# A change to a kernel

A Trainium2 kernel in raw Bass. Each change is traced through the code before it is run; then its result is given, and at the end why.

## The inputs

The reference program's inputs, by name, type and shape:

~~~text
x: float32 [64, 64, 256]
ctx_512: float32 [64, 64, 64]
L0_attn_Wq: float32 [16, 256, 16]
L0_attn_bq: float32 [16, 16]
L0_attn_Wk: float32 [4, 256, 16]
L0_attn_bk: float32 [4, 16]
L0_attn_Wv: float32 [4, 256, 16]
L0_attn_bv: float32 [4, 16]
L0_xattn_Wc: float32 [256, 256]
L0_xattn_bc: float32 [256]
L0_ffn_gate_weight: float32 [64, 256]
L0_ffn_Wg: float32 [64, 176, 256]
L0_ffn_Wu: float32 [64, 176, 256]
L0_ffn_Wd: float32 [64, 256, 176]
L0_ffn_Sg: float32 [352, 256]
L0_ffn_Su: float32 [352, 256]
L0_ffn_Sd: float32 [256, 352]
~~~

## The kernel

This version passes the check below. Parts that the changes do not touch are left out, as marked.

~~~python
import concourse.bass as bass
from concourse import mybir
from contextlib import ExitStack
F32 = mybir.dt.float32
BF16 = mybir.dt.bfloat16
I32 = mybir.dt.int32
U32 = mybir.dt.uint32
ALU = mybir.AluOpType
ACT = mybir.ActivationFunctionType
AX = mybir.AxisListType
B, S, E = 64, 64, 256
H, G, D = 16, 4, 16
NT = B * S // 128
GT = 4
NG = NT // GT
GB = 2 * GT
TOK = 128 * GT
HH = H // 2
HQ = H // 4
ZROW = (B * S + 96) * E // (128 * NG)
NZ = 262
FIRST, LAST = -12, 2 * NT + 10
# ... lines 23 to 32 left out
EB = 8
NOKEY = float(2 ** 20)
def due(value):
    return not isinstance(value, int) or value > 0
def ready(eng, value):
    return value if isinstance(value, int) else eng.to_reg(value)
def first(i):
    return isinstance(i, int) and i == 0
def before(i):
    return None if first(i) else i - 1
def unrolled(body, n):
    for i in range(n):
        body(i, i < n - 1)
def steps(eng, body, apart=1, n=NG):
    for i in range(apart):
        body(i, True)
    with eng.Fori(apart, n - 1) as i:
        body(i, True)
    body(n - 1, False)
class Ring:
    def __init__(self, uses):
        self.uses = uses
        self.at = {name: j for j, (name, _) in enumerate(uses)}
    def bank(self, name):
        return self.at[name] % NR
    def filled(self, name):
        return self.at[name] + 1
    def saved(self, name):
        j = self.at[name]
        who = self.uses[j][1]
        return who, sum(w == who for _, w in self.uses[:j + 1])
    def emptied(self, name):
# ... lines 65 to 72 stand in the diff
    return NG <= g < 2 * NG
def crossed(m):
    return NT <= m < 2 * NT
def routed(g):
    return NG <= g < 2 * NG
def ring_uses():
    uses = []
    for m in range(FIRST, LAST):
        if crossed(m - 2):
            uses.append((("OT", m - 2), "act"))
        if 0 <= m < 2 * NT:
            uses += [(("TP0", m), "act"), (("TP1", m), "act")]
        if crossed(m - 2):
            uses.append((("WC", m - 2), "dve"))
        if m % 4 == 1:
            if is_self((m + 7) // 4):
                uses.append((("XT0", (m + 7) // 4), "act"))
            if is_self((m + 3) // 4):
                uses.append((("Q1", (m + 3) // 4), "act"))
            if is_cross((m + 3) // 4):
                uses.append((("XT1", (m + 3) // 4), "act"))
            if routed((m - 9) // 4):
                uses.append((("LT", (m - 9) // 4), "dve"))
            if routed((m - 13) // 4):
                uses.append((("WP", (m - 13) // 4), "dve"))
        elif m % 4 == 2:
            if is_self((m + 6) // 4):
                uses.append((("XT1", (m + 6) // 4), "act"))
            if is_self((m + 2) // 4):
                uses.append((("VT", (m + 2) // 4), "act"))
        elif m % 4 == 3:
            if 0 <= (m + 5) // 4 < 2 * NG:
# ... lines 105 to 115 left out
def attention_phase(nc, ctx, mem, w):
    def sem(name):
        return ctx.enter_context(nc.semaphore(f"a_{name}"))
    X, ident, ident_bf, mask, half_pow, zeros = (mem[k] for k in ("X", "ident", "ident_bf", "mask", "half_pow", "zeros"))
    xh, xhT, qT, kT, kbd, vT, vbd, ET, E_, mx, mv, st, rstd, nmr, rc, att, oT = (
        mem[k] for k in ("xh", "xhT", "qT", "kT", "kbd", "vT", "vbd", "ET", "E", "mx", "amv", "ast", "arstd", "nmr",
                         "rc", "att", "oT"))
    Sc, O, banks = mem["Sc"], mem["O"], mem["ring"]
    xnT, WK, gate, desc, logT, lg, m4, r4, sc, gs, gs2, g8, gm, tmp, tmp2, t8, wa, rmv, rst, rrstd, rnmr = (
        mem[k] for k in ("xnT", "WK", "gate", "desc", "logT", "lg", "m4", "r4", "sc", "gs", "gs2", "g8", "gm", "tmp",
# ... lines 126 to 140 left out
    s_sc = sem("scores")
    s_mx = sem("score_max")
    s_sub = sem("score_shift")
    s_exp = sem("exp")
    s_pv = sem("pv")
# ... lines 146 to 156 left out
    s_rrs = sem("route_rstd")
    s_xn = sem("route_ln_out")
    s_row = [sem(f"rows_stored{k}") for k in range(2)]
    s_wst = [sem(f"weights_stored{k}") for k in range(2)]
    s_kept = sem("kept_scores")
    s_scaled = sem("scaled_scores")
    s_m4 = sem("logit_max")
    s_ex = sem("logit_exp")
    s_sm = sem("softmax_step")
    s_g8 = sem("groups_sorted")
    s_gm = sem("group_step")
    s_t8 = sem("experts_sorted")
    s_te = sem("experts_step")
    s_wa = sem("weights")
    s_wk = sem("weights_t_saved")
    saver = {"act": s_act, "dve": s_dve}
    ring = Ring(ring_uses())
    KDMA = 16 * H
    def bank(name):
        return banks[ring.bank(name)]
    def saved(name):
        who, count = ring.saved(name)
        return saver[who], count
    def emptied(name):
        who, count = ring.emptied(name)
        return saver[who], count
    with nc.Block() as block:
        @block.sync
        def _(sp):
            def block_keys(g):
                if is_self(g):
                    sp.wait_ge(s_k, g + 1)
# ... lines 189 to 195 stand in the diff
                        sp.dma_start(kbd[g % 2][D * h:D * (h + 1), c, :, h % HQ, :],
                                     kT[src:src + D, :].rearrange("p (b k) -> p b k", k=S)).then_inc(s_kbd, 16)
            def zero_rows(q):
                for y in w["sums"]:
                    sp.dma_start(y.rearrange("r e -> (r e)").rearrange("(q p a b) -> q p a b", q=NG, p=128, b=NZ)[q],
                                 zeros[:, 0:NZ].unsqueeze(1).to_broadcast([128, ZROW // NZ, NZ])).then_inc(s_zd, 16)
            def late_inputs():
                sp.dma_start(w["wc_sb"][:], w["wc"].rearrange("(c p) n -> p c n", p=128)).then_inc(s_ctx, 16)
                sp.dma_start(w["bc_sb"][:], w["bc"].partition_broadcast(128)).then_inc(s_ctx, 16)
                sp.dma_start(gate[:], w["gate"].rearrange("(c p) n -> p c n", p=128)).then_inc(s_ctx, 16)
            ctx_rows = w["ctx"].rearrange("(g n p) e -> g p n e", p=128, n=GT)
            ctx_keys = w["ctx"].rearrange("(g b k) e -> g k b e", k=S, b=GB)
            def load_ctx(i):
                if i >= 2:
                    sp.wait_ge(s_vb, 2 * (i - 1))
                sp.dma_start(w["ctxA"][:, i % 2], ctx_rows[i]).then_inc(s_c2[i % 2], 16)
                for h in range(2):
                    sp.dma_start(w["ctx2"][64 * h:64 * (h + 1), i % 2], ctx_keys[i]).then_inc(s_c2[i % 2], 16)
            rows = w["rows"][0:NT * 128, :].rearrange("(g t p) e -> g p t e", p=128, t=GT)
            def store_rows(g):
                sp.wait_ge(s_xn, GT * (g - NG + 1))
                sp.dma_start(rows[g - NG, :, :, 0:E], xhT[:, g % 2].rearrange("p c (a e) -> p (c a) e", e=E)).then_inc(s_row[g % 2], 16)
            def store_weights(g):
                sp.wait_ge(s_wa, g - NG + 1)
                sp.dma_start(rows[g - NG, :, :, E:E + NE], wa[:, g % 2, :, 0:NE]).then_inc(s_wst[g % 2], 16)
            x_rows = w["x"].rearrange("(n p) e -> p n e", p=128)
            for g in range(1, NG):
                sp.dma_start(X[:, g * GT:(g + 1) * GT, :], x_rows[:, g * GT:(g + 1) * GT, :]).then_inc(s_x, 16)
            for g in range(2 * NG):
                if g == 1:
                    sp.wait_ge(s_clr, 1)
                if routed(g - 3):
# ... lines 228 to 233 left out
                if g == 1:
                    late_inputs()
                    sp.dma_start(w["rows"][NT * 128:, :], zeros[0:CAP, 0:E + NE]).then_inc(s_zd, 16)
# ... lines 237 to 248 left out
        def _(pe):
# ... lines 250 to 253 left out
            def xt(g, v):
                out = empty_bank((f"XT{v}", g))
                for t in (0, 1):
                    pe.wait_ge(s_xh, 4 * g + 2 * v + t + 1)
                    for c in range(2):
                        last = nc.tensor.transpose(out[:, 256 * t + 128 * c:256 * t + 128 * (c + 1)],
                                                   xh[:, 2 * v + t, 128 * c:128 * (c + 1)], ident[:])
                last.then_inc(s_fill, 1)
            def project(name, weight, g):
                out = empty_bank(name)
                pe.wait_ge(*saved(("XT1", g)))
                for c in range(2):
                    last = nc.tensor.matmul(out[:], weight(c), xhT[:, g % 2, c, :], start=c == 0, stop=c == 1)
                last.then_inc(s_fill, 1)
            def keys(g):
                if is_self(g):
                    project(("K", g), lambda c: w["wkv_sb"][:, c, :], g)
                else:
                    out = empty_bank(("K", g))
                    if g == NG:
                        pe.wait_ge(s_ctx, 16 * 3)
                    pe.wait_ge(s_c2[g % 2], 48 * ((g - NG) // 2 + 1))
                    for u in range(2):
                        last = nc.tensor.transpose(out[:, 128 * u:128 * (u + 1)],
                                                   w["ctxA"][:, g % 2, 2 * u:2 * u + 2, :].rearrange("p t e -> p (t e)"),
                                                   ident[:])
                    last.then_inc(s_fill, 1)
            def queries(g, c):
                project((f"Q{c}", g), lambda e: w["wq_sb"][:, e, 128 * c:128 * (c + 1)], g)
            def values_t(g):
                out = empty_bank(("VT", g))
                pe.wait_ge(*saved(("K", g)))
                for b in range(GB):
# ... lines 287 to 313 stand in the diff
                for v in range(2):
                    out = empty_bank((f"TP{v}", m))
                    for j in range(4):
                        at = 512 * v + 128 * j
                        last = nc.tensor.transpose(out[:, 128 * j:128 * (j + 1)], E_[:, m % 2, at:at + 128], ident[:])
                    last.then_inc(s_fill, 1)
            def pv(m):
                g, t = m // GT, m % GT
                if t == 0:
                    if is_cross(g):
                        pe.wait_ge(s_vb, 2 * (g - NG + 1))
                    else:
                        pe.wait_ge(*saved(("VT", g)))
                pe.wait_ge(*saved(("TP1", m)))
                if m >= 1:
                    pe.wait_ge(s_att, m)
                for j in range(H // 2):
                    pair = pair_of(j)
                    for b in range(2):
                        last = nc.tensor.matmul(
                            O[64 * b:64 * (b + 1), 2 * VW * pair:2 * VW * (pair + 1)],
                            ET[:, m % 2, j, 64 * b:64 * (b + 1)],
                            vbd[:, g % 2, 2 * t + b, pair // 2].rearrange("p a v -> p (a v)"), start=True, stop=True)
                last.then_inc(s_pv, 1)
            def out_t(m):
                out = empty_bank(("OT", m))
                pe.wait_ge(s_att, m + 1)
                for c in range(2):
                    last = nc.tensor.transpose(out[:, 128 * c:128 * (c + 1)],
                                               att[:, m % 2, 128 * c:128 * (c + 1)], ident[:])
                last.then_inc(s_fill, 1)
            def wc(m):
                out = empty_bank(("WC", m))
                pe.wait_ge(*saved(("OT", m)))
                for c in range(2):
                    last = nc.tensor.matmul(out[:, 0:E], oT[:, m % 2, c, :], w["wc_sb"][:, c, :],
                                            start=c == 0, stop=c == 1)
                last.then_inc(s_fill, 1)
            def xn_t(g):
                for c in range(2):
                    out = empty_bank((f"XN{c}", g))
                    for t in range(GT):
                        if c == 0:
                            pe.wait_ge(s_xn, GT * (g - NG) + t + 1)
                        last = nc.tensor.transpose(out[:, 128 * t:128 * (t + 1)],
                                                   xhT[:, g % 2, t // 2, 256 * (t % 2) + 128 * c:256 * (t % 2) + 128 * (c + 1)],
                                                   ident[:])
                    last.then_inc(s_fill, 1)
            def logits(g):
                out = empty_bank(("LP", g))
                pe.wait_ge(*saved(("XN1", g)))
                for c in range(2):
                    last = nc.tensor.matmul(out[0:NE, :], gate[:, c, :], xnT[:, c, TOK * (g - NG):TOK * (g - NG + 1)],
                                            start=c == 0, stop=c == 1)
                last.then_inc(s_fill, 1)
            def logits_t(g):
                out = empty_bank(("LT", g))
                pe.wait_ge(*saved(("LP", g)))
                for t in range(GT):
                    last = nc.tensor.transpose(out[:, NE * t:NE * (t + 1)], logT[:, 128 * t:128 * (t + 1)],
                                               ident[0:NE, 0:NE])
                last.then_inc(s_fill, 1)
            def weights_t(g):
                out = empty_bank(("WP", g))
                pe.wait_ge(s_wa, g - NG + 1)
                for t in range(GT):
                    last = nc.tensor.transpose(out[:, 128 * t:128 * (t + 1)], wa[:, g % 2, t, :], ident[:])
# ... lines 381 to 388 stand in the diff
                    probs_t(m)
                if crossed(m - 2):
                    wc(m - 2)
                if m % 4 == 1:
                    if is_self((m + 7) // 4):
                        xt((m + 7) // 4, 0)
                    if is_self((m + 3) // 4):
                        queries((m + 3) // 4, 1)
                    if is_cross((m + 3) // 4):
                        xt((m + 3) // 4, 1)
                    if routed((m - 9) // 4):
                        logits_t((m - 9) // 4)
                    if routed((m - 13) // 4):
                        weights_t((m - 13) // 4)
                elif m % 4 == 2:
                    if is_self((m + 6) // 4):
                        xt((m + 6) // 4, 1)
                    if is_self((m + 2) // 4):
                        values_t((m + 2) // 4)
                elif m % 4 == 3:
                    if 0 <= (m + 5) // 4 < 2 * NG:
                        keys((m + 5) // 4)
                    if routed((m - 7) // 4):
                        xn_t((m - 7) // 4)
                else:
                    if is_self((m + 4) // 4):
                        queries((m + 4) // 4, 0)
                    if is_cross((m + 4) // 4):
# ... lines 417 to 424 stand in the diff
                act.wait_ge(s_rs, g + 1)
                if g >= 1:
                    act.wait_ge(s_fill, ring.filled((f"XT{t // 2}", g - 1)))
                nc.scalar.activation(xh[:, t, :], X[:, GT * (g % NG) + t, :], ACT.Identity,
                                     bias=nmr[:, g % 2, t:t + 1], scale=rstd[:, g % 2, t:t + 1]).then_inc(s_xh, 1)
            def xt(g, v):
                name = (f"XT{v}", g)
                act.wait_ge(s_fill, ring.filled(name))
                src = bank(name)[:].rearrange("p (t c q) -> p c t q", t=2, c=2)
# ... lines 434 to 440 stand in the diff
                    nc.scalar.copy(xhT[:, g % 2, :, cols].rearrange("p c (t q) -> p c t q", t=2), src).then_inc(s_act, 1)
            def keys(g):
                name = ("K", g)
                act.wait_ge(s_fill, ring.filled(name))
                if g >= 1:
                    act.wait_ge(s_kbd, KDMA * g)
                src = bank(name)
                if is_cross(g):
                    for t in (0, 1):
                        last = nc.scalar.copy(kT[:].rearrange("p (u t q) -> p u t q", u=2, t=2)[:, :, t, :],
                                              src[64 * t:64 * (t + 1), 0:256].rearrange("p (u q) -> p u q", u=2))
                    last.then_inc(s_act, 1)
                else:
                    nc.scalar.activation(kT[:], src[0:64, :], ACT.Identity,
                                         bias=w["bkv_sb"][0:64, :]).then_inc(s_k, 1)
                    if g == 0:
                        first_keys()
                    src = src[64:128, :].rearrange("p (b k) -> p b k", k=S)
                    nc.scalar.activation(vT[64:128], src.unsqueeze(2).to_broadcast([64, GB, 2, S]),
# ... lines 460 to 466 stand in the diff
                                     scale=SCALE, bias=w["bqs_sb"][:, c:c + 1]).then_inc(s_act, 1)
            def values(g):
                name = ("VT", g)
                act.wait_ge(s_fill, ring.filled(name))
                if g == 0:
                    act.wait_ge(s_clr, 4)
                if g >= 2:
                    act.wait_ge(s_pv, 4 * (g - 1))
                for h in range(2):
                    rows = slice(64 * h, 64 * (h + 1))
                    last = nc.scalar.copy(vbd[rows, g % 2, :, :, h, 0:D],
                                          bank(name)[rows, :].rearrange("p (b g d) -> p b g d", g=G, d=D))
                last.then_inc(s_act, 1)
            def out_t(m):
                name = ("OT", m)
                act.wait_ge(s_fill, ring.filled(name))
                nc.scalar.copy(oT[:, m % 2].rearrange("p c q -> p (c q)"), bank(name)[:, 0:E]).then_inc(s_act, 1)
            def probs(m):
                if m >= 2:
                    act.wait_ge(s_pv, m - 1)
                for v in range(2):
                    name = (f"TP{v}", m)
                    act.wait_ge(s_fill, ring.filled(name))
                    nc.scalar.copy(ET[:, m % 2, 4 * v:4 * v + 4].rearrange("p j q -> p (j q)"),
                                   bank(name)[:]).then_inc(s_act, 1)
            def route_norm(g):
                act.wait_ge(s_rrs, g - NG + 1)
                if g >= NG + 2:
                    act.wait_ge(s_row[g % 2], 16 * ((g - NG) // 2))
                    act.wait_ge(s_fill, ring.filled(("XN1", g - 2)))
                else:
                    act.wait_ge(s_fill, ring.filled(("Q1", g - 2 if g - 2 < NG else NG - 1)))
                for t in range(GT):
                    nc.scalar.activation(xhT[:, g % 2, t // 2, 256 * (t % 2):256 * (t % 2 + 1)],
                                         X[:, GT * (g - NG) + t, :], ACT.Identity,
# ... lines 502 to 520 left out
            def exp(m):
                act.wait_ge(s_sub, m + 1)
                nc.scalar.activation(E_[:, m % 2, :], E_[:, m % 2, :], ACT.Exp).then_inc(s_exp, 1)
            def first_keys():
                act.wait_ge(s_k, 1)
                for h in range(HH):
                    src = 16 * (2 + h // HQ)
                    act.dma_start(kbd[0][D * h:D * (h + 1), 1, :, h % HQ, :],
                                  kT[src:src + D, :].rearrange("p (b k) -> p b k", k=S)).then_inc(s_kbd, 16)
# ... lines 530 to 532 left out
            for m in range(FIRST, LAST):
                if crossed(m - 2):
                    out_t(m - 2)
                if 0 <= m < 2 * NT:
# ... lines 537 to 562 left out
                if 0 <= m + 1 < 2 * NT:
                    exp(m + 1)
                if m % 4 == 1:
                    if is_self((m + 3) // 4):
                        queries((m + 3) // 4, 1)
                    if is_cross((m + 3) // 4):
                        xt((m + 3) // 4, 1)
                    if routed((m - 13) // 4):
                        weights_t((m - 13) // 4)
                elif m % 4 == 2:
                    if is_self((m + 2) // 4):
                        values((m + 2) // 4)
                elif m % 4 == 3:
                    if routed((m - 7) // 4):
                        xn_t((m - 7) // 4)
                else:
                    if is_self((m + 4) // 4):
                        queries((m + 4) // 4, 0)
                    if is_cross((m + 4) // 4):
                        xt((m + 4) // 4, 0)
                    if routed((m - 8) // 4):
                        logits((m - 8) // 4)
        @block.vector
        def _(dve):
            def stats(g, t):
                if g == 0 and t == 0:
                    dve.wait_ge(s_x0, 16)
                if g == 1 and t == 0:
                    dve.wait_ge(s_x, n_x)
                if is_cross(g) and t == 0:
                    dve.wait_ge(s_res, 4 * (g - NG) + 4)
                nc.vector.bn_stats(st[:, t, :], X[:, GT * (g % NG) + t, :]).then_inc(s_st, 1)
            def meanvar(g, t):
                if t == 0 and g >= 2:
                    dve.wait_ge(s_rs, g - 1)
# ... lines 598 to 611 stand in the diff
                o = O[:, 0:H * VW].rearrange("p (h v) -> p h v", v=VW)
                nc.vector.reciprocal(rc[:, m % 2, :], o[:, :, D]).then_inc(s_rc, 1)
            def output(m):
                o = O[:, 0:H * VW].rearrange("p (h v) -> p h v", v=VW)
                if crossed(m - 2):
                    dve.wait_ge(s_fill, ring.filled(("OT", m - 2)))
                elif m >= 2:
                    dve.wait_ge(s_res, m - 1)
                dve.wait_ge(s_rc, m + 1)
                nc.vector.tensor_tensor(att[:, m % 2, :].rearrange("p (h d) -> p h d", d=D), o[:, :, 0:D],
                                        rc[:, m % 2, :].unsqueeze(2).to_broadcast([128, H, D]),
                                        ALU.mult).then_inc(s_att, 1)
            def wc(m):
                name = ("WC", m)
                dve.wait_ge(s_fill, ring.filled(name))
                if m % GT == 0:
                    dve.wait_ge(s_b, m // GT - NG + 1)
                nc.vector.tensor_tensor(X[:, m - NT, :], bank(name)[:, 0:E], X[:, m - NT, :], ALU.add).then_inc(s_dve, 1)
            def route_stats(m):
                n = m - NT
                dve.wait_ge(s_dve, ring.saved(("WC", m))[1])
                nc.vector.bn_stats(rst[:, n % GT, :], X[:, n, :]).then_inc(s_rst, 1)
            def route_meanvar(m):
                n = m - NT
                if n % GT == 0 and n >= 2 * GT:
                    dve.wait_ge(s_rrs, n // GT - 1)
                dve.wait_ge(s_rst, n + 1)
                nc.vector.bn_aggr(rmv[:, n // GT % 2, n % GT, :], rst[:, n % GT, :]).then_inc(s_rmv, 1)
            def logits(g):
                i, name = g - NG, ("LT", g)
                dve.wait_ge(s_fill, ring.filled(name))
                lt = bank(name)[:, 0:GT * NE].rearrange("p (t e) -> p t e", e=NE)
                nc.vector.reduce_max(m4[:], lt, AX.X).then_inc(s_m4, 1)
                dve.wait_ge(s_m4, i + 1)
                nc.vector.tensor_tensor(lg[:], lt, m4[:].unsqueeze(2).to_broadcast([128, GT, NE]),
                                        ALU.subtract).then_inc(s_dve, 1)
            def groups(g):
# ... lines 649 to 652 left out
                nc.vector.reduce_sum(r4[:], lg[:], AX.X).then_inc(s_sm, 1)
                nc.vector.reduce_max(gs[:], lg[:].rearrange("p t (g e) -> p (t g) e", e=NE // NGRP),
                                     AX.X).then_inc(s_sm, 1)
# ... lines 656 to 691 left out
            for m in range(FIRST, LAST):
                if 0 <= m + 1 < 2 * NT:
# ... lines 694 to 703 left out
                if 0 <= m - 1 < 2 * NT:
# ... lines 705 to 707 left out
                if 0 <= m - 1 < 2 * NT:
# ... lines 709 to 724 left out
        def _(pool):
# ... lines 726 to 750 left out
            def keep(g):
                i = g - NG
                pool.wait_ge(s_gm, 5 * (i + 1))
                nc.gpsimd.tensor_tensor(tmp[:].rearrange("p t (g e) -> p (t g) e", e=NE // NGRP),
                                        lg[:].rearrange("p t (g e) -> p (t g) e", e=NE // NGRP),
                                        gm[:].unsqueeze(2).to_broadcast([128, GT * NGRP, NE // NGRP]),
                                        ALU.mult).then_inc(s_kept, 1)
                pool.wait_ge(s_kept, i + 1)
                nc.gpsimd.tensor_tensor(sc[:], tmp[:], r4[:].unsqueeze(2).to_broadcast([128, GT, NE]),
                                        ALU.mult).then_inc(s_scaled, 1)
            def weigh(g):
# ... lines 762 to 766 left out
                nc.gpsimd.tensor_tensor(wa[:, g % 2, :, 0:NE], sc[:], wa[:, g % 2, :, NE:2 * NE],
                                        ALU.mult).then_inc(s_wa, 1)
            def residual(m):
                pool.wait_ge(s_att, m + 1)
                nc.gpsimd.tensor_tensor(X[:, m, :], X[:, m, :], att[:, m % 2, :], ALU.add).then_inc(s_res, 1)
            def bias(g):
# ... lines 773 to 776 left out
                nc.gpsimd.tensor_tensor(X[:, GT * i:GT * (i + 1), :], X[:, GT * i:GT * (i + 1), :],
                                        w["bc_sb"][:].unsqueeze(1).to_broadcast([128, GT, E]),
# ... lines 779 to 787 left out
            nc.gpsimd.memset(kbd[1][:], 0.0).then_inc(s_clr, 1)
# ... lines 789 to 794 left out
            for m in range(FIRST, LAST):
# ... lines 796 to 809 left out
                if 0 <= m - 1 < NT:
                    residual(m - 1)
def shared_phase(nc, ctx, mem, w):
    def sem(name):
        return ctx.enter_context(nc.semaphore(f"h_{name}"))
    X, ident, xnT, WK, kw, top, tokf, slot, mark, lastk, sg, su, hT, sh, tokens = (
        mem[k] for k in ("X", "ident", "xnT", "WK", "kw", "top", "tokf", "slot", "mark", "lastk", "sg", "su", "hT",
# ... lines 817 to 833 left out
    with nc.Block() as block:
# ... lines 835 to 891 left out
        def _(pool):
# ... lines 893 to 900 left out
            def add(i):
                pool.wait_ge(s_sh, 2 * (i + 1))
                nc.gpsimd.tensor_tensor(X[:, bass.ds(GT * i, GT), :], X[:, bass.ds(GT * i, GT), :], sh[:],
# ... lines 904 to 907 left out
        def _(dve):
# ... lines 909 to 920 left out
            nc.vector.tensor_reduce(lastk[NE:128, 0:1], kw[NE:128, :], AX.X, ALU.min).then_inc(s_tok, 1)
            dve.wait_ge(s_tok, 3)
            nc.vector.tensor_scalar(lastk[NE:128, 1:2], lastk[NE:128, 0:1], float(NT * 128),
# ... lines 924 to 933 left out
            nc.vector.tensor_scalar(tokf[NE:128, 0:CAP - 1], mark[NE:128, 0:CAP - 1], float(NT * 128), None, ALU.add)
            nc.vector.tensor_scalar(tokf[NE:128, CAP - 1:CAP], lastk[NE:128, 2:3], -1.0, float(NT * 128),
# ... lines 936 to 941 left out
def experts_phase(nc, ctx, mem, w):
# ... lines 943 to 945 left out
        mem[k] for k in ("ident", "tokens", "xg", "xT", "sil", "hid", "outs", "wcol", "own", "lastone"))
# ... lines 947 to 962 left out
    with nc.Block() as block:
# ... lines 964 to 1092 left out
        def _(pool):
            def gather(i, j):
# ... lines 1095 to 1098 left out
                pool.indirect_dma_start(xg[:, j, :], None, w["rows"],
# ... lines 1100 to 1124 left out
def final_phase(nc, ctx, mem, w):
    def sem(name):
        return ctx.enter_context(nc.semaphore(f"f_{name}"))
    X, WK, lastsb, y0, y1 = (mem[k] for k in ("X", "WK", "lastsb", "y0", "y1"))
# ... lines 1129 to 1136 left out
    sums = [y[0:NT * 128, :].rearrange("(g t p) e -> g p t e", p=128, t=GT) for y in w["sums"]]
    out = w["out"].rearrange("(g t p) e -> g p t e", p=128, t=GT)
    with nc.Block() as block:
# ... lines 1140 to 1146 left out
        def _(act):
            for g in range(NG):
                act.wait_ge(s_x, g + 1)
                act.dma_start(out[g], X[:, GT * g:GT * (g + 1), :]).then_inc(s_out, 16)
            act.wait_ge(s_out, 16 * NG)
        @block.tensor
        def _(pe):
            pe.wait_ge(s_last, 16)
            for b in range(2 * NG):
                if b >= 8:
                    pe.wait_ge(s_xo, b - 7)
                for t in range(2):
                    at = 256 * b + 128 * t
                    last = nc.tensor.matmul(P[b % 8][:, E * t:E * (t + 1)], WK[0:NE, at:at + 128], lastsb[:],
# ... lines 1161 to 1163 left out
        def _(pool):
            for g in range(NG):
                rows = slice(GT * g, GT * (g + 1))
                pool.wait_ge(s_y[g], 32)
                nc.gpsimd.tensor_tensor(y0[:, rows, :], y0[:, rows, :], y1[:, rows, :], ALU.add).then_inc(s_sum, 1)
        @block.vector
        def _(dve):
            def over(b):
                dve.wait_ge(s_ov, b + 1)
                xt = X[:, 2 * b:2 * b + 2, :]
# ... lines 1174 to 1176 left out
            for g in range(NG):
# ... lines 1178 to 1182 left out
                rows = slice(GT * g, GT * (g + 1))
                nc.vector.tensor_tensor(X[:, rows, :], X[:, rows, :], y0[:, rows, :], ALU.add).then_inc(s_x, 1)
def decoder_layer(nc, x, ctx_rows, wq, bq, wk, bk, wv, bv, wc, bc, gate, sgu, sd, wgu, wd, out):
    ctx = ExitStack()
    with ctx:
        def sb(name, shape, dt=F32):
            return stack[-1].enter_context(nc.sbuf_tensor(name, shape, dt))
        def pb(name, shape, dt=F32):
            return stack[-1].enter_context(nc.psum_tensor(name, shape, dt))
        stack = [ctx]
        rows_d = nc.dram_tensor("rows_d", (NT * 128 + CAP, E + NE), F32, kind="Internal").ap()
        sums_d = [nc.dram_tensor(f"sum{k}_d", (NT * 128 + CAP, E), F32, kind="Internal").ap() for k in range(2)]
        lasts_d = nc.dram_tensor("lasts_d", (NE, E), F32, kind="Internal").ap()
        mem = {}
        mem["X"] = sb("X", [128, NT, E])
        mem["ident"] = sb("ident", [128, 128])
        mem["half_pow"] = sb("half_pow", [128, GT])
        mem["mv"] = sb("mv", [128, GT, 2])
        mem["st"] = sb("st", [128, GT, 6])
        mem["rstd"] = sb("rstd", [128, GT])
        w = dict(gate=gate, x=x, ctx=ctx_rows, wq=wq, bq=bq, wk=wk, bk=bk, wv=wv, bv=bv, wc=wc, bc=bc, rows=rows_d,
                 sums=sums_d, lasts=lasts_d, wgu=wgu, wd=wd, out=out)
        mem["WK"] = sb("WK", [128, NT * 128])
        early = ExitStack()
        stack.append(early)
        mem["xnT"] = sb("xnT", [128, 2, NT * 128])
        attn = ExitStack()
        stack.append(attn)
        for name, shape in (("gate", [128, 2, NE]), ("desc", [128, TOK]), ("logT", [NE, TOK]), ("lg", [128, GT, NE]),
                            ("m4", [128, GT]), ("r4", [128, GT]), ("sc", [128, GT, NE]), ("gs", [128, GT * NGRP]),
                            ("gs2", [128, GT * NGRP]), ("g8", [128, GT, 8]), ("gm", [128, GT * NGRP]),
                            ("tmp", [128, GT, NE]), ("tmp2", [128, GT, NE]), ("t8", [128, GT, 8]),
                            ("wa", [128, 2, GT, 2 * NE]), ("rmv", [128, 2, GT, 2]), ("rst", [128, GT, 6]),
                            ("rrstd", [128, 2, GT]), ("rnmr", [128, 2, GT])):
# ... lines 1217 to 1223 stand in the diff
        mem["arstd"] = sb("arstd", [128, 2, GT])
        mem["nmr"] = sb("nmr", [128, 2, GT])
        mem["xh"] = sb("xh", [128, GT, E])
        mem["xhT"] = sb("xhT", [128, 2, 2, TOK])
        mem["qT"] = sb("qT", [128, 2, 2, TOK])
        mem["kT"] = sb("kT", [64, TOK])
        mem["kbd"] = [sb(f"kbd{k}", [128, 2, GB, HQ, S]) for k in range(2)]
        mem["vT"] = sb("vT", [128, GB, 2, S])
        mem["vbd"] = sb("vbd", [128, 2, GB, G, 2, VW])
        mem["ET"] = sb("ET", [128, 2, H // 2, 128])
        mem["E"] = sb("E", [128, 2, H * S])
        mem["mx"] = sb("mx", [128, 2, H])
        mem["rc"] = sb("rc", [128, 2, H])
        mem["att"] = sb("att", [128, 2, E])
        mem["oT"] = sb("oT", [128, 2, 2, 128])
        w["wq_sb"] = sb("wq_sb", [128, 2, E])
        w["wkv_sb"] = sb("wkv_sb", [128, 2, 2 * G * D])
        w["wc_sb"] = sb("wc_sb", [128, 2, E])
        w["bq_sb"] = sb("bq_sb", [128, 2])
        w["bqs_sb"] = sb("bqs_sb", [128, 2])
        w["bkv_sb"] = sb("bkv_sb", [128, 1])
# ... lines 1245 to 1251 stand in the diff
        s_zero = ctx.enter_context(nc.semaphore("const_fill"))
        s_vconst = ctx.enter_context(nc.semaphore("constants_dve"))
        w["s_in"] = ctx.enter_context(nc.semaphore("inputs"))
        w["s_x0"] = ctx.enter_context(nc.semaphore("x_first"))
        w["s_x"] = ctx.enter_context(nc.semaphore("x_rest"))
        w["s_ctx"] = ctx.enter_context(nc.semaphore("ctx"))
        w["n_in"], w["n_x"] = 16 * 6, 16 * (NG - 1)
        s_half = ctx.enter_context(nc.semaphore("const_half"))
        with nc.Block() as block:
            @block.gpsimd
            def _(pool):
                for n, (m, value) in enumerate(((mem["ident"], 0.0), (mem["mask"], 0.0))):
                    nc.gpsimd.memset(m[:], value).then_inc(s_zero, 1)
                pool.wait_ge(s_zero, 2)
                nc.gpsimd.affine_select(out=mem["ident"][:], in_=mem["ident"][:], compare_op=ALU.not_equal, fill=1.0,
                                        base=0, pattern=[[-1, 128]], channel_multiplier=1).then_inc(s_const, 1)
                for h in range(2):
# ... lines 1269 to 1275 stand in the diff
                nc.gpsimd.iota(mem["desc"][:], pattern=[[-1, TOK]], base=NT * 128, channel_multiplier=0,
                               allow_small_or_imprecise_dtypes=True).then_inc(s_const, 1)
            @block.vector
            def _(dve):
                for h in range(2):
                    nc.vector.memset(mem["halfmask"][64 * h:64 * (h + 1), h:h + 1], 1.0)
                    nc.vector.memset(mem["halfmask"][64 * h:64 * (h + 1), 1 - h:2 - h], 0.0)
                nc.vector.memset(mem["kbd"][0][:], 0.0)
                nc.vector.memset(zeros[:], 0.0)
                dve.wait_ge(s_const, 1)
                nc.vector.tensor_copy(mem["ident_bf"][:], mem["ident"][:]).then_inc(s_vconst, 1)
            @block.sync
            def _(sp):
                x_rows = x.rearrange("(n p) e -> p n e", p=128)
                sp.dma_start(mem["X"][:, 0:GT, :], x_rows[:, 0:GT, :]).then_inc(w["s_x0"], 16)
                sp.dma_start(w["wkv_sb"][:, :, 0:G * D], wk.rearrange("(c p) n -> p c n", p=128)).then_inc(w["s_in"], 16)
                sp.dma_start(w["wkv_sb"][:, :, G * D:], wv.rearrange("(c p) n -> p c n", p=128)).then_inc(w["s_in"], 16)
                sp.dma_start(w["bkv_sb"][0:64, :], bk).then_inc(w["s_in"], 16)
                sp.dma_start(w["bkv_sb"][64:128, :], bv).then_inc(w["s_in"], 16)
                sp.dma_start(w["bq_sb"][:], bq).then_inc(w["s_in"], 16)
                sp.dma_start(w["wq_sb"][:], wq.rearrange("(c p) n -> p c n", p=128)).then_inc(w["s_in"], 16)
        attention_phase(nc, ctx, mem, w)
        attn.close()
        stack.pop()
        mem["banks"] = [pb(f"bank{k}", [128, 512]) for k in range(8)]
        mem["tokens"] = sb("tokens", [CAP, NE], I32)
        w["sgu_sb"] = sb("sgu_sb", [128, 2, 2 * MS])
        w["sd_sb"] = sb("sd_sb", [128, 3, E])
        w["wgu_sb"] = sb("wgu_sb", [128, EB, 8 * MH])
        w["wd_sb"] = sb("wd_sb", [MH, EB, 2 * E])
        w["s_w"] = [ctx.enter_context(nc.semaphore(f"expert_weights{j}")) for j in range(EB)]
        s_iota = ctx.enter_context(nc.semaphore("router_constants"))
# ... lines 1308 to 1320 left out
        mem["kw"] = sb("kw", [128, NT * 128])
# ... lines 1322 to 1330 left out
        with nc.Block() as block:
            @block.gpsimd
            def _(pool):
                nc.gpsimd.iota(mem["slot"][:], pattern=[[1, CAP]], base=0, channel_multiplier=0,
# ... lines 1335 to 1348 left out
        with nc.Block() as block:
            @block.gpsimd
            def _(pool):
# ... lines 1352 to 1354 left out
                for m, op, fill in ((mem["own"], ALU.not_equal, 0.0), (mem["lastone"], ALU.not_equal, 1.0)):
                    nc.gpsimd.affine_select(out=m[:], in_=m[:], compare_op=op, fill=fill, base=-(CAP - 1),
                                            pattern=[[0, 1]], channel_multiplier=1).then_inc(s_half, 1)
        experts_phase(nc, ctx, mem, w)
        mem["lastsb"] = sb("lastsb", [NE, E])
        mem["y0"] = sb("y0", [128, NT, E])
        mem["y1"] = sb("y1", [128, NT, E])
        final_phase(nc, ctx, mem, w)
def kernel(**inputs):
# ... lines 1364 to 1370 left out
    arrays = {
        "x": a["x"].reshape(B * S, E),
        "ctx_rows": a["ctx_512"].reshape(B * S, G * D),
# ... lines 1374 to 1392 left out
    aps["out"] = nc.dram_tensor("out_dram", (B * S, E), F32, kind="ExternalOutput").ap()
    decoder_layer(nc, **aps)
    r = run_bass_kernel_spmd(nc, [ins], core_ids=[0])
    return r.results[0]["out_dram"].reshape(B, S, E)
~~~

## The check

Each version is built for the chip and then run in the instruction-level simulator with its race detector on. The run must end, and the outputs must be finite and agree with the reference within bounds. A version can fail by a data race, a semaphore race, a deadlock, NaN or inf, wrong values, a read of memory that it has not written, or a refusal by the build. The simulator fills memory that was never written with NaN and refuses most reads of bytes that still belong to an earlier tile.

## Change 1, to the kernel above

~~~diff
--- before.py
+++ after.py
@@ -65,8 +65,8 @@
         j = self.at[name] - NR
         return self.saved(self.uses[j][0]) if j >= 0 else None
 def pair_of(j):
-    r, c, m = j // 4, j // 2 % 2, j % 2
-    return 4 * c + 2 * r + m
+    r, c = j // 2, j % 2
+    return 4 * c + r
 def is_self(g):
     return 0 <= g < NG
 def is_cross(g):
@@ -189,7 +189,7 @@
                 else:
                     sp.wait_ge(*saved(("K", g)))
                 if g >= 2:
-                    sp.wait_ge(s_sc, 4 * (g - 1))
+                    sp.wait_ge(s_sc, 2 * (g - 1))
                 for c in range(1 if g == 0 else 2):
                     for h in range(HH):
                         src = 16 * (2 * c + h // HQ)
@@ -287,27 +287,32 @@
                     last = nc.tensor.transpose(out[:, 64 * b:64 * (b + 1)],
                                                vT[64:128, b].rearrange("p a k -> p (a k)"), ident[64:128, 64:128])
                 last.then_inc(s_fill, 1)
-            def scores(m):
-                g, t = m // GT, m % GT
+            def scores(p):
+                g, t = 2 * p // GT, 2 * p % GT
                 cross = is_cross(g)
                 if t == 0:
                     pe.wait_ge(s_kbd, KDMA * (g + 1))
                     pe.wait_ge(*saved(("XT1" if cross else "Q1", g)))
-                if m >= 2:
-                    pe.wait_ge(s_sub, m - 1)
-                for c in range(2):
-                    if not cross:
-                        for r, b in ((0, 0), (1, 0), (0, 1), (1, 1)):
-                            rows = slice(64 * r, 64 * (r + 1))
-                            nc.tensor.matmul(Sc[m % 2][64 * b:64 * (b + 1), r, 256 * c:256 * (c + 1)],
-                                             ident_bf[rows, rows], mask[rows, :], start=True, stop=False)
-                    for r, b in ((0, 0), (1, 0), (0, 1), (1, 1)):
-                        rows = slice(64 * r, 64 * (r + 1))
-                        at = 128 * t + 64 * b
-                        last = nc.tensor.matmul(Sc[m % 2][64 * b:64 * (b + 1), r, 256 * c:256 * (c + 1)],
-                                                qT[rows, g % 2, c, at:at + 64],
-                                                kbd[g % 2][rows, c, 2 * t + b].rearrange("p h k -> p (h k)"),
-                                                start=cross, stop=True)
+                if p >= 1:
+                    pe.wait_ge(s_sub, 2 * p)
+                if not cross:
+                    for r in range(0, 4, 2):
+                        for k, b in ((0, 0), (1, 0), (0, 1), (1, 1)):
+                            rows = slice(64 * k, 64 * (k + 1))
+                            nc.tensor.matmul(Sc[64 * b:64 * (b + 1), r + k, :], ident_bf[rows, rows], mask[rows, :],
+                                             start=True, stop=False)
+                for n in range(2):
+                    for c in range(2):
+                        for b in range(2):
+                            at = 128 * (t + n) + 64 * b
+                            for r in range(4):
+                                rows = slice(32 * r, 32 * (r + 1))
+                                last = nc.tensor.matmul(
+                                    Sc[64 * b:64 * (b + 1), r, 256 * n + 128 * c:256 * n + 128 * (c + 1)],
+                                    qT[rows, g % 2, c, at:at + 64],
+                                    kbd[g % 2][rows, c, 2 * (t + n) + b, 2 * (r % 2):2 * (r % 2) + 2].rearrange(
+                                        "p h k -> p (h k)"), start=cross, stop=cross or (n == 1 and c == 1),
+                                    tile_position=(32 * r, 64 * b))
                 last.then_inc(s_sc, 1)
             def probs_t(m):
                 pe.wait_ge(s_exp, m + 1)
@@ -381,8 +386,8 @@
                 last.then_inc(s_fill, 1)
             pe.wait_ge(s_in, n_in)
             for m in range(FIRST, LAST):
-                if 0 <= m + 1 < 2 * NT:
-                    scores(m + 1)
+                if 0 <= m - 1 < 2 * NT:
+                    pv(m - 1)
                 if crossed(m - 2):
                     out_t(m - 2)
                 if 0 <= m < 2 * NT:
@@ -417,8 +422,8 @@
                         xt((m + 4) // 4, 0)
                     if routed((m - 8) // 4):
                         logits((m - 8) // 4)
-                if 0 <= m - 1 < 2 * NT:
-                    pv(m - 1)
+                if m % 2 == 0 and 0 <= m + 2 < 2 * NT:
+                    scores(m // 2 + 1)
         @block.scalar
         def _(act):
             def normalize(g, t):
@@ -434,7 +439,7 @@
                 cols = slice(256 * v, 256 * (v + 1))
                 if is_cross(g):
                     if v == 0:
-                        act.wait_ge(s_sc, 4 * (g - 1))
+                        act.wait_ge(s_sc, 2 * (g - 1))
                     nc.scalar.activation(qT[:, g % 2, :, cols].rearrange("p c (t q) -> p c t q", t=2), src,
                                          ACT.Identity, scale=SCALE).then_inc(s_act, 1)
                 else:
@@ -460,7 +465,7 @@
                                          ACT.Identity, bias=w["bkv_sb"][64:128, :]).then_inc(s_act, 1)
             def queries(g, c):
                 if c == 0 and g >= 2:
-                    act.wait_ge(s_sc, 4 * (g - 1))
+                    act.wait_ge(s_sc, 2 * (g - 1))
                 name = (f"Q{c}", g)
                 act.wait_ge(s_fill, ring.filled(name))
                 nc.scalar.activation(qT[:, g % 2, c, :], bank(name)[:], ACT.Identity,
@@ -598,14 +603,15 @@
                 dve.wait_ge(s_st, 4 * g + t + 1)
                 nc.vector.bn_aggr(mv[:, g % 2, t, :], st[:, t, :]).then_inc(s_mv, 1)
             def shift(m):
-                dve.wait_ge(s_sc, m + 1)
-                sc = Sc[m % 2][:].rearrange("p r (h k) -> p (r h) k", k=S)
-                nc.vector.reduce_max(mx[:, m % 2, :], sc, AX.X).then_inc(s_mx, 1)
+                dve.wait_ge(s_sc, m // 2 + 1)
+                sc = Sc[:, :, 256 * (m % 2):256 * (m % 2 + 1)].rearrange("p r (h k) -> p r h k", k=S)
+                nc.vector.reduce_max(mx[:, m % 2, :].rearrange("p (r h) -> p r h", r=4), sc, AX.X).then_inc(s_mx, 1)
                 if m >= 2:
                     dve.wait_ge(s_fill, ring.filled(("TP1", m - 2)))
                 dve.wait_ge(s_mx, m + 1)
-                nc.vector.tensor_tensor(E_[:, m % 2, :].rearrange("p (h k) -> p h k", k=S), sc,
-                                        mx[:, m % 2, :].unsqueeze(2).to_broadcast([128, H, S]),
+                nc.vector.tensor_tensor(E_[:, m % 2, :].rearrange("p (r h k) -> p r h k", r=4, k=S), sc,
+                                        mx[:, m % 2, :].rearrange("p (r h) -> p r h", r=4).unsqueeze(3).to_broadcast(
+                                            [128, 4, 4, S]),
                                         ALU.subtract).then_inc(s_sub, 1)
             def recip(m):
                 dve.wait_ge(s_pv, m + 1)
@@ -1217,7 +1223,7 @@
             mem[name] = sb(name, shape)
         mem["zeros"] = zeros = sb("zeros", [128, E + NE])
         mem["ident_bf"] = sb("ident_bf", [128, 128], BF16)
-        mem["mask"] = sb("mask", [128, HQ * S], BF16)
+        mem["mask"] = sb("mask", [128, HH * S], BF16)
         mem["halfmask"] = sb("halfmask", [128, 2])
         mem["amv"] = sb("amv", [128, 2, GT, 2])
         mem["ast"] = sb("ast", [128, GT, 6])
@@ -1245,7 +1251,7 @@
         w["bc_sb"] = sb("bc_sb", [128, E])
         w["ctxA"] = sb("ctxA", [128, 2, GT, G * D])
         w["ctx2"] = sb("ctx2", [128, 2, GB, G * D])
-        mem["Sc"] = [pb(f"Sc{k}", [128, 2, 512]) for k in range(2)]
+        mem["Sc"] = pb("Sc", [128, 4, 512])
         mem["O"] = pb("O", [128, 512])
         mem["ring"] = [pb(f"ring{k}", [128, 512]) for k in range(NR)]
         s_const = ctx.enter_context(nc.semaphore("constants"))
@@ -1269,7 +1275,7 @@
                     m = mem["mask"][64 * h:64 * (h + 1), :].rearrange("p (h k) -> p h k", k=S)
                     pool.wait_ge(s_const, h + 1)
                     nc.gpsimd.affine_select(out=m, in_=m, compare_op=ALU.is_ge, fill=MASKED,
-                                            base=0, pattern=[[0, HQ], [-1, S]],
+                                            base=0, pattern=[[0, HH], [-1, S]],
                                             channel_multiplier=1).then_inc(s_const, 1)
                 pool.wait_ge(s_const, 3)
                 nc.gpsimd.memset(mem["half_pow"][:], -0.5).then_inc(s_const, 1)
~~~

### Trace

1. The diff, hunk by hunk.
 - `pair_of`: maps E chunk j to a head pair as 4c + r with r = j//2, c = j%2.
 - `block_keys`: `s_sc` threshold 4(g-1) becomes 2(g-1).
 - `scores(p)`: two tiles per call, one `Sc` of four banks, a 512-column mask matmul, 32-row score matmuls with `tile_position`, a new `s_sub` wait, one `s_sc` increment per pair.
 - PE loop: `pv(m - 1)` moves to the start of the iteration; `scores(m // 2 + 1)` goes to the end of even iterations.
 - ACT `xt` and `queries`: `s_sc` thresholds halved.
 - `shift`: reads half of each of four banks, with 4-D views.
 - Allocation: `mask` goes from 256 to 512 columns, `Sc` from 2 x 2 banks to 1 x 4; the mask's `affine_select` pattern is widened.

2. Head layout. `kbd[...][D * h:D * (h + 1), c, :, h % HQ, :]` puts head h of chunk c at partitions 16h, column block h%4. Row tile r covers partitions 32r to 32r+31, so heads 2r and 2r+1, whose blocks are 2(r%2) and 2(r%2)+1. For r = 3 these are heads 6 and 7, blocks 2 and 3, and the code takes `2 * (r % 2):2 * (r % 2) + 2`, that is 2:4. The rest of those rows in the slice is zero by the existing fill. Output for head 8c+2r+i lands in bank r at 256n + 128c + 64i.

3. Does PV use the same order? `shift` reads columns 256(m%2) onward, so E position is 4r + 2c + i, and 128-column chunk j = 2r + c. The pair is head//2 = 4c + r, which the new `pair_of` returns: j = 5 gives r = 2, c = 1, pair 6, heads 12 and 13. `pair // 2` = 3 is their key group (head//4 = 3), matching `src = 16 * (2 * c + h // HQ)`. The permutation agrees.

4. Mask and accumulation. Eight 64-column blocks cover both tiles n = 0, 1; `affine_select` with `[[0, HH], [-1, S]]` matches the [64, 8, 64] view. Each bank and half b gets one `start=True` over 512 columns, then four `start=False` matmuls on disjoint 128-column ranges. The Trainium skill's PSUM page says such a matmul adds where the bit is set, so all add onto the mask. Omitting stop on the first three is harmless on the chip: that page says the last flag has no observable effect. The final one for every r and b (n = 1, c = 1) does carry stop. In the cross half each matmul is a complete product with `start=True`; a later start in the bank clears bits, not data, and nothing accumulates.

5. Row tiles sharing a bank. Is there a collision? Bank 1's mask comes from rows 64-127 (k = 1), its scores from rows 32-63; bank 2's mask from rows 0-63, its scores from rows 64-95. The PSUM page warns that different row tiles must not write one bank at once. Issue order per b is: bank 0 and bank 1 masks, then bank 2 and bank 3 masks, then scores r = 0..3. Score r = 1, b = 0 needs array rows 32-63, held by the bank 2 mask, which itself follows the bank 0 mask on those rows; the bank 1 mask was issued before it. Score r = 2, b = 0 needs rows 64-95, held by the bank 3 mask, issued after the bank 2 mask. The TensorE page has matmuls start and complete in program order, so each bank's mask is finished when the blocking mask is. Successive score matmuls keep bank r to row tile r, and the two b use different quadrants. Bank 2 is where doubt remains, though no overlap follows.

6. Legality. Row starts 0/32/64/96 and column starts 0/64 match `tile_position=(32 * r, 64 * b)` and both operands' start partitions. Outputs of 128 or 512 fp32 stay in one bank. The `shift` subtract has one PSUM input, `sc`, with `mx` in SBUF; its views have three free dims: [4, 4, 64]. The `mx` view broadcasts over a trailing 64. `Sc` keeps four banks in total; SBUF grows 512 bytes per partition.

7. `s_sc` counts. There are 64 tiles, so 32 pairs. Group g-2 ends with pair 2g-3, so its completion is count 2(g-1): g = 2 gives 2, g = 15 gives 28. That is the value in `block_keys`, `xt` and `queries`. `shift(m)` waits m//2 + 1: m = 0 and 1 wait 1; m = 63 waits 32. The loop runs m = -2 (pair 0) through m = 60 (pair 31). Other `s_sc` waits in the left-out lines cannot be seen.

8. Overwrite of the single-buffered `Sc`. Scores p waits `s_sub` >= 2p: p = 1 needs 2, so shifts 0 and 1 have finished their subtract, and each subtract follows its `reduce_max` through `s_mx`. All readers are done before any of the four banks is written. DVE reads begin only after `s_sc` on the last matmul, and earlier matmuls complete before it. Reuse of `mx[:, m % 2]`: for even m, `s_sc` at p + 1 implies `s_sub` >= m; for odd m, `s_sub` >= m-1, which covers shift m-2. Both close.

9. Deadlock at the new wait? At the end of PE iteration m (even), pair m/2+1 waits for shift(m+1). The left-out DVE lines are guarded by `0 <= m + 1`, consistent with shift(m+1) in iteration m. It needs `s_sc` m/2+1, issued at PE iteration m-2, and `TP1` of m-1, filled at PE iteration m-1. The previous DVE iteration's `recip(m-2)` needs pv(m-2), issued at the start of PE iteration m-1. Trip m = 0: pair 1 waits shift(1), which needs pair 0, issued at m = -2. Trip m = 60: pair 31 waits 62, shift(61), from pair 30 at m = 58. No printed cycle.

10. The moved `pv(m - 1)`. It needs `TP1` of m-1 saved (ACT `probs`, fed by PE iteration m-1), `s_att` >= m-1 (output(m-2), fed by pv in PE iteration m-1), and for t = 0 `VT` of g, filled at iteration 4g-2, long before 4g+1. The cross `s_vb` wait is for the same group's values; its producer is not printed. Nothing it waits for comes from the current PE iteration.

11. Inputs of the earlier pair. For t = 0, pair 2g is issued at the end of m = 4g-2; `Q1` or `XT1` of g was issued at 4g-3, and the key fill at 4g-5. ACT's save follows exp(4g-2), which needs pair 2g-1 from m = 4g-4. For g = 0 the order on PE is nearly the old one. Tile n = 1 reads the same qT and kbd buffers, covered by the group's waits.

12. Weighing: layout, counts, buffer reuse and progress all close. The riskiest new access is the score write to bank 2 from rows 64-95 after a mask written from rows 0-63. Remaining doubt lies in unseen lines and in a check stricter about row tiles. The forecast is a pass.

Verdict before the run: it passes the check (chance of passing: 75 in 100).

### Result

The version passed the check. It also gave the right result on a Trainium2 chip.

## Why change 1 passed

A near version deadlocked:

~~~text
DeadlockException: Deadlock detected!
simulate(): machine quiescent with 7 timeline(s) still parked — deadlock:
  Core 0: PE waits for ACT, ACT waits for PE.
  The program has branches, so an instruction said to be still to come may never run.
  Core 0: PE is stuck at I-1134 (EventSemaphore, just before kernel.py:259): a_ring_act (Sem115) is 39 and must be >= 40. ACT I-4677 (Activation, kernel.py:471) would add 1, but comes 1 instruction after I-4676, where ACT is stuck; 216 more instructions would add to it.
[cut]
~~~

From that version to this one:

~~~diff
--- before.py
+++ after.py
@@ -440,5 +440,5 @@
                 if is_cross(g):
                     if v == 0:
-                        act.wait_ge(s_sc, 4 * (g - 1))
+                        act.wait_ge(s_sc, 2 * (g - 1))
                     nc.scalar.activation(qT[:, g % 2, :, cols].rearrange("p c (t q) -> p c t q", t=2), src,
                                          ACT.Identity, scale=SCALE).then_inc(s_act, 1)
@@ -466,5 +466,5 @@
             def queries(g, c):
                 if c == 0 and g >= 2:
-                    act.wait_ge(s_sc, 4 * (g - 1))
+                    act.wait_ge(s_sc, 2 * (g - 1))
                 name = (f"Q{c}", g)
                 act.wait_ge(s_fill, ring.filled(name))
~~~

Rule, from the code: once `scores(p)` does `last.then_inc(s_sc, 1)` once per pair, every `s_sc` threshold must count pairs. The riskiest place is `act.wait_ge(s_sc, 2 * (g - 1))` in `queries` and `xt`. It guards `qT[:, g % 2]`, last read by group g-2, whose last pair 2g-3 brings the count to 2(g-1). PE issues that pair at the end of iteration 4g-8; ACT reaches `queries(g, 0)` at 4g-4, so the wait can be met.

The near version kept `4 * (g - 1)`. At g = 2 that asks 4, which pair 3, at the end of PE iteration 4, can still supply. At g = 3 it asks 8, in iteration 8. By the end of PE iteration 8 only pairs 0 to 5 are issued, count 6. In iteration 9 PE stops in `xt(4, 0)`, waiting for a ring bank.

The message fits: the ring's ACT uses through `("TP1", 8)` number 39, and `("Q0", 3)` is the 40th. PE needs `a_ring_act` 40, which the `queries` activation would add, while ACT is stuck one instruction earlier. The message does not name ACT's semaphore; that it is `s_sc` is likely, from the only differing lines. The `xt` threshold alone was not run.

The trace in hindsight. Step 7 decided it: it recounted `s_sc` in pairs and found 2(g-1) exact, including for `xt` and `queries`. Step 9's "No printed cycle" traced only the `s_sub` wait; it did not follow ACT's `s_sc` wait against PE's ring wait, the very cycle in the near version. The printed lines close it: pair 2g-3 is issued four iterations before ACT asks. Steps 7, 9 and 10 leaned on left-out lines: other `s_sc` waits, the DVE loop and the `s_vb` producer. The simulator run settles these for the check. Step 5's row-tile doubt about bank 2 is not settled by that run; the right result on the chip shows no harm there.

To carry over. When a change makes one increment cover two units of work, convert every wait on that semaphore, and check for each wait on another engine that the needed increment is issued before the incrementing engine blocks on that engine.
